# A change to a kernel

A Trainium2 kernel in raw Bass. Each change is traced through the code before it is run; then its result is given, and at the end why.

## The kernel

This version passes the check below. Parts that the changes do not touch are left out, as marked.

~~~python
from contextlib import ExitStack
import math
import concourse.bass as bass
from concourse import mybir
P = 128
F32 = mybir.dt.float32
BF16 = mybir.dt.bfloat16
U32 = mybir.dt.uint32
ALU = mybir.AluOpType
ACT = mybir.ActivationFunctionType
AX_X = mybir.AxisListType.X
def hybrid_block_kernel(nc, t, out):
    B, S, C = t["L0_attn_a_x"].shape
    T = B * S
    NT = T // P
    NCH, CT = 4, NT // 4
    CW = CT * P
    BPC = CW // S
    DI, NS = t["L0_attn_a_A_log"].shape
    KC = t["L0_attn_a_conv_w"].shape[1]
    NE, _, FI = t["L0_ffn_We1"].shape
    NI = FI // P
    RH = t["L0_ffn_Wr1"].shape[1]
    NH, HD = 16, C // 16
# ... lines 25 to 31 stand in the diff
            return ctx.enter_context(nc.sbuf_tensor(name, shape, dt))
        def sem(name):
            return ctx.enter_context(nc.semaphore(name))
        bank = [ctx.enter_context(nc.psum_tensor(f"bank{i}", [P, 512], F32)) for i in range(8)]
        X = sb("X", [P, NT, C])
        D = sb("D", [P, NT, C])
        U = sb("U", [P, NT, C])
        SQ = sb("SQ", [P, NT * C])
        xT = SQ
        arena = sb("arena", [P, 4 * 2 * T])
        ident = sb("ident", [P, P])
# ... lines 43 to 50 stand in the diff
        st_mean = sb("st_mean", [P, NT])
        st_sd = sb("st_sd", [P, NT])
        st_r = sb("st_r", [P, NT])
# ... lines 54 to 64 stand in the diff
        nw = sb("nw", [P, 1])
        nb = sb("nb", [P, 1])
        cw = sb("cw", [P, 2, KC])
# ... lines 68 to 72 left out
        conv = sb("conv", [P, 2, 2, CW])
        BCs = sb("BCs", [P, T], BF16)
        bcr = sb("bcr", [P, 2, CW])
        bcm = sb("bcm", [P, 2, CW], BF16)
        NR = 4
        decay = sb("decay", [P, NR, BPC, S])
        xpad_f = xpad[:].rearrange("p s h b t -> p (s h b t)")
# ... lines 80 to 115 stand in the diff
        cmask_f = arena[:, 9760:9760 + P]
        bqk_r = arena[0:1, 8704:9728].rearrange("p (h d) -> p h d", d=32)
        one1 = sb("one1", [1, 1])
# ... lines 119 to 131 left out
        yat = conv_f[:, 2 * S:4 * S].rearrange("p (s q h d) -> p s q h d", s=2, q=QT, h=NH)
        yT = conv_f[:, 4 * S:6 * S].rearrange("p (s t) -> p s t", s=2)
        ld_x = sem("ld_x")
        ld_a = sem("ld_a")
# ... lines 136 to 141 stand in the diff
        st_cp = sem("st_cp")
        st_const = sem("st_const")
        st_A = sem("st_A")
        st_rope = sem("st_rope")
        st_bq = sem("st_bq")
# ... lines 147 to 149 left out
        def chunk(c, n=CT):
            return bass.ds(c * n, n)
        def cols(c, n=CW):
            return bass.ds(c * n, n)
        def bcast(ap, n):
            return ap.unsqueeze(ap.ndim).broadcast_to(list(ap.shape) + [n])
        act_steps = sem("act_steps")
        def apart(a):
            a.sem_inc(act_steps, 1)
        LN = {k: {q: sem(f"{k}_{q}") for q in ("m", "c", "q", "v", "s", "r")} for k in ("ln0", "ln1", "lnf0", "lnb", "lnf1")}
        def ln_vector(v, k, src, dst):
            s = LN[k]
            nc.vector.tensor_reduce(st_sum[:], src, AX_X, ALU.add).then_inc(s["m"], 1)
            v.wait_ge(s["m"], 1)
            nc.vector.tensor_scalar(st_mean[:], st_sum[:], 1.0 / C, None, ALU.mult).then_inc(s["m"], 1)
# ... lines 165 to 180 left out
        m1_st, m1_tr, m1_xn, m1_xz, m1_xe, m1_ze, m1_cd, m1_cv, m1_xc = (
            sem("m1_" + q) for q in ("st", "tr", "xn", "xz", "xe", "ze", "cd", "cv", "xc"))
        m2_mm, m2_ab, m2_ex, m2_re, m2_hi, m2_r, m2_md, m2_st, m2_ln = (
# ... lines 184 to 240 stand in the diff
            for n in range(NT):
                nc.vector.max(top8[:, n, :], gate[:, n, :]).then_inc(f["g"], 1)
            g[0] += NT
            for n in range(NT):
# ... lines 245 to 337 stand in the diff
        def s_bank(s, u):
            return bank[(SU * s + u) % 4]
        def t_bank(u):
# ... lines 341 to 344 left out
        def probsT(g, kt):
            qw = S - kt * P
            at = 0 if kt == 0 else GH * S
            return PT[:, g % 2, at:at + GH * qw].rearrange("p (j q) -> p j q", q=qw)
        def attention_scalar(a):
            f = AS
            ln_scalar(a, "lnb", D)
            def exps(b, s, g):
                a.wait_ge(f["t"], b * 3 * NG + 3 * g + 3)
                for r, (qt, j0, nj) in enumerate(HQ):
                    a.wait_ge(f["m"], b * 3 * NG + 3 * g + r + 1)
                    kw = (qt + 1) * P
                    for j in range(nj):
                        last = nc.scalar.activation(probs(s, g, qt)[:, j0 + j, :],
                                                    s_bank(s, KU + 3 * g + r)[:, j * kw:(j + 1) * kw], ACT.Exp,
                                                    bias=ngm[:, g % 2, qt, j0 + j:j0 + j + 1])
# ... lines 361 to 386 left out
        def attention_vector(v):
            f = AS
            ln_vector(v, "lnb", X[:], D[:])
            def maxima(b, s, g):
                v.wait_ge(f["se"], b * SU + 3 * g + 3)
                for r, (qt, j0, nj) in enumerate(HQ):
                    v.wait_ge(f["s"], b * 3 * NG + 3 * g + r + 1)
                    sc = s_bank(s, KU + 3 * g + r)[:].rearrange("p (j k) -> p j k", j=nj)
# ... lines 395 to 449 left out
        def attention_tensor(pe):
# ... lines 451 to 482 left out
            def o_transposes(b, s, g):
# ... lines 484 to 486 left out
                for qt in range(QT):
                    at = (g % 2) * S + qt * P
# ... lines 489 to 548 left out
        def _(sp):
# ... lines 550 to 552 left out
            def load(key, s, dst, src, **how):
                sp.dma_start(dst, src, **how).then_inc(s, 16)
                n_ld[key] += 16
            def rows(v):
                return v.rearrange("(a n) -> a n", a=1)
# ... lines 558 to 568 left out
            load("a", ld_a, Am[:], t["L0_attn_a_A_log"].rearrange("(h p) n -> p h n", h=2))
            load("a", ld_a, wout_n, t["L0_attn_a_W_out"])
            load("a", ld_a, sel_f, t["c_sel"])
            sp.wait_ge(st_wbc, 1)
# ... lines 573 to 608 stand in the diff
            nc.gpsimd.memset(xpad[:], 0.0).then_inc(st_zero, 1)
            nc.gpsimd.memset(decay[:, :, :, 0:1], 0.0).then_inc(st_zero, 1)
            pool.wait_ge(st_wbc, 1)
# ... lines 612 to 618 stand in the diff
            pool.wait_ge(ld_b, LOADED_B)
            nc.gpsimd.tensor_copy(cmask[:].rearrange("p (j k) -> p j k", k=P),
                                  cmask_f.unsqueeze(1).broadcast_to([P, 512 // P, P])).then_inc(st_const, 1)
# ... lines 622 to 628 stand in the diff
                cos, sin = rope[0:p, 0, :, :], rope[0:p, 1, :, :]
                for first, second, op in ((0, 1, ALU.subtract), (1, 0, ALU.add)):
                    nc.gpsimd.tensor_tensor(wa, pair[:, :, :, first], cos, ALU.mult).then_inc(st_rope, 1)
                    nc.gpsimd.tensor_tensor(wb, pair[:, :, :, second], sin, ALU.mult).then_inc(st_rope, 1)
# ... lines 633 to 637 left out
            with pool.Fori(0, NCH) as c:
                for n in range(NS):
                    pool.wait_ge(m3_cs, c * NS + n + 1 + 2)
                    for h in range(2):
                        k = 2 * n + h
                        pool.wait_ge(m3_sc, c * 2 * NS + k + 1 + NR)
                        nc.gpsimd.tensor_tensor(hst[:, k % NR, :], hst[:, k % NR, :], Csb[:, n % 2, :],
                                                ALU.mult).then_inc(m3_hc, 1)
            pool.wait_ge(m3_x, 2 * NCH)
            nc.gpsimd.memset(arena[:, 0:8192], 0.0).then_inc(st_qz, 1)
# ... lines 648 to 653 stand in the diff
            act.sem_inc(m1_ze, 2)
            act.sem_inc(m1_xc, 4)
# ... lines 656 to 664 stand in the diff
            ln_scalar(act, "ln0", U)
            ln_scalar(act, "ln1", D)
            act.wait_ge(ld_a, LOADED_A)
# ... lines 668 to 690 left out
            with act.Fori(0, NCH // 2) as i:
                for s in range(2):
                    c = 2 * i + s
                    for h in range(2):
                        act.wait_ge(m2_mm, 3 * c + h + 1)
                        apart(act)
                        nc.scalar.activation(dt_[:, h, cols(c)], bank[2 * s + h][:], ACT.Abs,
                                             bias=bdt[:, h:h + 1]).then_inc(m2_ab, 1)
# ... lines 699 to 727 left out
        def _(v):
            v.sem_inc(m1_cv, 4)
            v.sem_inc(m2_re, 4)
            v.sem_inc(m2_r, 2)
# ... lines 732 to 741 stand in the diff
            ln_vector(v, "ln0", X[:], U[:])
            nc.vector.tensor_tensor(U[:], U[:], bcast(st_r[:], C), ALU.mult).then_inc(LN["ln0"]["r"], 1)
# ... lines 744 to 752 stand in the diff
            with v.Fori(0, NCH // 2) as i:
                for s in range(2):
# ... lines 755 to 792 left out
            with v.Fori(0, NCH) as c:
# ... lines 794 to 827 left out
                nc.vector.tensor_tensor(U[:, chunk(c), :], bank[6][:].rearrange("p (n c) -> p n c", c=C),
                                        U[:, chunk(c), :], ALU.add).then_inc(m3_x, 1)
                v.wait_ge(m3_x, 2 * c + 1)
                nc.vector.tensor_tensor(X[:, chunk(c), :], X[:, chunk(c), :], U[:, chunk(c), :], ALU.add)\
# ... lines 832 to 838 stand in the diff
        @block.tensor
# ... lines 840 to 848 stand in the diff
            pe.wait_ge(ld_a, LOADED_A)
            for e in range(4):
                last = nc.tensor.transpose(bank[0][:, e * P:(e + 1) * P], win_n[:, e, :], ident[:])
            last.then_inc(st_tr, 1)
# ... lines 853 to 856 left out
            last.then_inc(st_tr, 1)
            for d in range(2):
                nc.tensor.transpose(bank[2][:, d * P:(d + 1) * P], wbc_n[:, d * P:(d + 1) * P], ident[:])
            for d in range(2):
# ... lines 861 to 867 stand in the diff
            for g in range(2 * NG):
# ... lines 869 to 875 stand in the diff
                    c = 2 * i + s
                    pe.wait_ge(m1_st, c + 1)
                    for n in range(CT):
# ... lines 879 to 909 left out
            with pe.Fori(0, NCH) as c:
                def spread(n):
                    for what, (s_free, need, s_done) in enumerate(
                            ((m3_b, c * 2 * NS + 2 * n + 2, m3_bb), (m3_cs, c * NS + n + 1, m3_cb))):
                        pe.wait_ge(s_free, need)
                        col = what * NS + n
# ... lines 916 to 942 left out
_OUTS = [((8, 256, 128), "float32")]
def _constants():
    import numpy as np
    P, NS, NE, NH, HD = 128, 16, 8, 16, 8
# ... lines 947 to 949 left out
    theta = 1.0 / 10000.0 ** (np.arange(0, HD, 2, dtype=np.float32) / HD)
    ang = np.arange(NH, dtype=np.float32)[:, None] * theta[None, :].astype(np.float32)
    scale = np.concatenate([np.full((NH, 1), 1.0 / np.sqrt(HD)), np.ones((NH, 1))])
# ... lines 953 to 959 stand in the diff
    import concourse.bacc as _bacc
    from concourse import mybir as _mybir
# ... lines 962 to 968 left out
    shape, dtype = _OUTS[0]
# ... lines 970 to 973 left out
~~~

## The check

Each version is built for the chip and then run in the instruction-level simulator with its race detector on. The run must end, and the outputs must be finite and agree with the reference within bounds. A version can fail by a data race, a semaphore race, a deadlock, NaN or inf, wrong values, a read of memory that it has not written, or a refusal by the build. The simulator fills memory that was never written with NaN and refuses most reads of bytes that still belong to an earlier tile.

## Change 1, to the kernel above

~~~diff
--- before.py
+++ after.py
@@ -25,7 +25,6 @@
     NG, GH = 4, 4
     QT = S // P
     EPS = 1e-5
-    NX = NE + 1
     assert C == P and DI == 2 * P and BPC == 2 and QT == 2 and NG * GH == NH
     with ExitStack() as ctx:
         def sb(name, shape, dt=F32):
@@ -43,8 +42,6 @@
         identb = sb("identb", [P, P], BF16)
         sel = sb("sel", [P, 2 * NS], BF16)
         cmask = sb("cmask", [P, 512], BF16)
-        iota = sb("iota", [P, NE])
-        rope = sb("rope", [P, 2, 2 * NH, HD // 2])
         stage = sb("stage", [P, 2, CT, C])
         xnT = sb("xnT", [P, 2, CW])
         st_sum = sb("st_sum", [P, NT])
@@ -54,11 +51,12 @@
         def part(k):
             return arena[:, k * 2 * T:(k + 1) * 2 * T].rearrange("p (h t) -> p h t", h=2)
         xc, zs, dt_, dtx = part(0), part(1), part(2), part(3)
-        w_nat = sb("w_nat", [P, 4 * C + 2 * DI + DI + DI])
+        w_nat = sb("w_nat", [P, 4 * C + 2 * DI + DI + DI + P])
         win_n = w_nat[:, 0:512].rearrange("p (e d) -> p e d", e=4)
         wdt_n = w_nat[:, 512:1024].rearrange("p (e d) -> p e d", e=2)
         wbc_n = w_nat[:, 1024:1280]
         wout_n = w_nat[:, 1280:1536]
+        NX = NE + 1
         winT = sb("winT", [P, 4, P])
         wdtT = sb("wdtT", [P, 2, 2, P])
         wboT = sb("wboT", [P, 4, P])
@@ -80,36 +78,72 @@
         inp = xpad_f[:, 0:NR * CW].rearrange("p (s t) -> p s t", s=NR)
         hst = conv[:].rearrange("p s h t -> p (s h) t")
         Csb = bcr
-        ybuf = sb("ybuf", [P, 2, CW])
-        w1 = sb("w1", [P, NX, FI])
-        w2 = sb("w2", [P, NX, NI, C])
-        b1n = sb("b1n", [NX * NI, P])
-        b1T = sb("b1T", [P, NX * NI])
-        b2r = sb("b2r", [NX, C])
+        ybuf = xnT
+        NB, UB = -(-((2 * T + NE * (P - 1)) // P) // 4) * 4, 4
+        EW = FI + NI + NI * C + C
+        SW = C + 1
+        w1 = sb("w1", [P, FI])
+        w2 = sb("w2", [P, NI, C])
+        bs2 = sb("bs2", [P, C])
+        we = sb("we", [P, NE, EW])
+        b1n = w_nat[0:NX * NI, 1536:1536 + P]
+        b1s = sb("b1s", [P, NI])
         wr1 = sb("wr1", [P, RH])
         wr2 = sb("wr2", [RH, NE])
         br1 = sb("br1", [RH, 1])
         br2 = sb("br2", [P, NE])
         r1 = ybuf[0:RH, :, :]
-        gate = sb("gate", [P, NT, NE])
-        gex = sb("gex", [P, NT, NE])
+        tri = sb("tri", [P, P])
+        ones = sb("ones", [P, P])
+        iota = sb("iota", [P, NB])
+        iotaP = sb("iotaP", [P, NT])
+        fresh = sb("fresh", [P, NE, NT])
+        dest = sb("dest", [P, 2, NT])
+        gate = w_nat[:, 0:128].rearrange("p (n e) -> p n e", n=NT)
+        gex = w_nat[:, 128:256].rearrange("p (n e) -> p n e", n=NT)
         gmx = sb("gmx", [P, NT])
         gsum = sb("gsum", [P, NT])
         top8 = sb("top8", [P, NT, 8])
         idx8 = sb("idx8", [P, NT, 8], U32)
         idxf = sb("idxf", [P, NT, 2])
         wk = sb("wk", [P, 4, NT])
-        pick = sb("pick", [P, 2, NT, NE])
-        wts = sb("wts", [P, NT, NX])
-        wst = sb("wst", [P, 2, CT, NX])
-        wtT = w_nat[0:NX, 0:2 * CW].rearrange("p (s t) -> p s t", s=2)
-        acc = bcr[:].rearrange("p s (n c) -> p s n c", c=C)
-        hT = arena[:, 8192:12288].rearrange("p (s i t) -> p s i t", s=2, i=NI)
+        pick = w_nat[:, 1216:1472].rearrange("p (q n e) -> p q n e", q=2, n=NT)
+        both = w_nat[:, 256:384].rearrange("p (n e) -> p n e", n=NT)
+        tot = w_nat[:, 512:640].rearrange("p (e n) -> p e n", e=NE)
+        run = w_nat[:, 640:768].rearrange("p (e n) -> p e n", e=NE)
+        more = w_nat[:, 768:896].rearrange("p (e n) -> p e n", e=NE)
+        nblk = sb("nblk", [P, NE])
+        endb = sb("endb", [P, NE])
+        begb = sb("begb", [P, NE])
+        posn = w_nat[:, 384:512].rearrange("p (n e) -> p n e", n=NT)
+        slotf = sb("slotf", [P, 2, NT])
+        slot = sb("slot", [P, 2, NT], U32)
+        past = w_nat[:, 896:1216].rearrange("p (b e) -> p b e", b=NB)
+        ebf = sb("ebf", [P, NB])
+        eb = sb("eb", [P, NB], mybir.dt.int32)
+        hole = sb("hole", [P, SW])
+        pay = arena[:, 8192:8192 + 2 * NT * SW].rearrange("p (q n w) -> p q n w", q=2, n=NT)
+        yin = arena[:, 8192:8192 + 2 * NT * C].rearrange("p (q n c) -> p q n c", q=2, n=NT)
+        at = 8192 + 2 * NT * SW
+        wst = arena[:, at:at + 2 * EW].rearrange("p (s w) -> p s w", s=2)
+        at += 2 * EW
+        xrow = arena[:, at:at + UB * SW].rearrange("p (s w) -> p s w", s=UB)
+        at += UB * SW
+        xbT = arena[:, at:at + UB * P].rearrange("p (s w) -> p s w", s=UB)
+        assert at + UB * P <= 16384
+        hbT = conv[:].rearrange("p s h t -> p (s h t)").rearrange("p (s i t) -> p s i t", s=UB, i=NI)
+        hsT = [decay[:].rearrange("p r b t -> p (r b t)").rearrange("p (i t) -> p i t", i=NI),
+               xpad_f[:, 0:NI * CW].rearrange("p (i t) -> p i t", i=NI)]
+        yrow = bcr[:].rearrange("p s t -> p (s t)")[:, 0:UB * C].rearrange("p (s c) -> p s c", s=UB)
+        drow = sb("drow", [P, UB], U32)
+        slots = [nc.dram_tensor(f"slots{k}", [NB * P, SW], F32).ap() for k in range(2)]
+        results = nc.dram_tensor("results", [2 * T, C], F32).ap()
         wat = sb("wat", [P, 3 * C])
         ra = arena[:, 8192:8320].rearrange("p (h i) -> p h i", h=2 * NH)
         rb = arena[:, 8320:8448].rearrange("p (h i) -> p h i", h=2 * NH)
         wqk = sb("wqk", [P, 2 * NH, 32])
-        bat = sb("bat", [1, 2 * C])
+        bat = arena[0:1, 9888:9888 + 2 * C]
+        rope = arena[:, 10144:10400].rearrange("p (q h i) -> p q h i", q=2, h=2 * NH)
         bra = arena[0:1, 8448:8576].rearrange("p (h i) -> p h i", h=2 * NH)
         brb = arena[0:1, 8576:8704].rearrange("p (h i) -> p h i", h=2 * NH)
         sel_f = arena[:, 9728:9728 + 2 * NS]
@@ -136,6 +170,7 @@
         ld_f = sem("ld_f")
         ld_b = sem("ld_b")
         n_ld = {"x": 0, "a": 0, "f": 0, "b": 0}
+        st_hole = sem("st_hole")
         st_zero = sem("st_zero")
         st_wbc = sem("st_wbc")
         st_tr = sem("st_tr")
@@ -184,57 +219,114 @@
             sem("m2_" + q) for q in ("mm", "ab", "ex", "re", "hi", "r", "md", "st", "ln"))
         m3_dt, m3_dx, m3_a, m3_bb, m3_cb, m3_cs, m3_b, m3_sc, m3_hc, m3_ns, m3_ya, m3_y, m3_o, m3_x = (
             sem("m3_" + q) for q in ("dt", "dx", "a", "bb", "cb", "cs", "b", "sc", "hc", "ns", "ya", "y", "o", "x"))
-        FS = [{q: sem(f"f{k}_{q}") for q in ("st", "tr", "xt", "r1", "r1s", "lg", "g", "ga", "ws", "wt", "wc",
-                                             "bp", "l1", "h", "l2", "acc", "x")} for k in range(2)]
+        FS = {q: sem(f"f_{q}") for q in (
+            "st", "tr", "xt", "r1", "r1s", "lg", "g", "ge", "ga", "mk", "pf", "ix", "eb", "py", "sc",
+            "l1", "h", "l2", "x", "ld", "bt", "bx", "wc", "b1", "bh", "b2", "by", "bd", "so", "yl", "dn")}
+        RUN = dict(st=NCH, tr=NCH, xt=NCH, r1=NCH, r1s=NCH, lg=NCH, g=2 * NT + 26, ge=2, ga=2, mk=1, pf=2, ix=1, eb=1,
+                   py=4, sc=16 * 2 * NT, l1=NCH * NI, h=NCH * NI, l2=NCH, x=NCH + 1, ld=16 * NB, bt=NB, bx=NB, wc=NB,
+                   b1=NB, bh=NB, b2=NB, by=NB, bd=NB, so=16 * NB, yl=16 * 2 * NCH, dn=2 * NT)
+        holes = sem("holes")
         AS = {q: sem(f"a_{q}") for q in ("st", "tr", "ln", "q", "k", "v", "ve", "s", "m", "se", "t", "te", "o", "oe",
                                          "ot", "rd", "y", "yt", "ye", "p", "x", "xb")}
         def ffn_scalar(a, k, ln):
-            f = FS[k]
+            f = FS
             ln_scalar(a, ln, D)
             with a.Fori(0, NCH // 2) as i:
                 for s in range(2):
                     c = 2 * i + s
-                    a.wait_ge(f["tr"], c + 1 + 2)
+                    a.wait_ge(f["tr"], c + 1 + 2 + k * RUN["tr"])
                     apart(a)
                     nc.scalar.activation(xT[:, cols(c)], bank[6 + s][:], ACT.Copy).then_inc(f["xt"], 1)
-                    a.wait_ge(f["r1"], c + 1)
+                    a.wait_ge(f["r1"], c + 1 + k * RUN["r1"])
                     nc.scalar.activation(r1[:, s, :], bank[4 + s][0:RH, :], ACT.Relu,
                                          bias=br1[:, 0:1]).then_inc(f["r1s"], 1)
-            a.wait_ge(f["g"], GATE_EXP)
+            a.wait_ge(f["ge"], 1 + k * RUN["ge"])
             nc.scalar.activation(gex[:], gex[:], ACT.Exp).then_inc(f["ga"], 1)
-            a.wait_ge(f["g"], GATE_DIFF)
+            a.wait_ge(f["ge"], 2 + k * RUN["ge"])
             nc.scalar.activation(wk[:, 1, :], wk[:, 0, :], ACT.Exp, scale=1.0 / 2).then_inc(f["ga"], 1)
             with a.Fori(0, NCH // 2) as i:
                 for s in range(2):
                     c = 2 * i + s
-                    for e in range(NX):
-                        a.wait_ge(f["l2"], c * NX + e + 1)
-                        for b in range(NI):
-                            a.wait_ge(f["l1"], c * NX * NI + e * NI + b + 1)
-                            nc.scalar.activation(hT[:, (s + e) % 2, b, :], bank[b][:], ACT.Silu,
-                                                 bias=b1T[:, e * NI + b:e * NI + b + 1]).then_inc(f["h"], 1)
-        GATE_EXP, GATE_DIFF = 3, 4 + 2 + 2 * NT + 1
+                    a.wait_ge(f["l2"], c + 1 + k * RUN["l2"])
+                    for b in range(NI):
+                        a.wait_ge(f["l1"], c * NI + b + 1 + k * RUN["l1"])
+                        nc.scalar.activation(hsT[s][:, b, :], bank[b][:], ACT.Silu,
+                                             bias=b1s[:, b:b + 1]).then_inc(f["h"], 1)
+            def x_out(n, u):
+                a.wait_ge(f["bt"], n + u + 1 + UB + k * RUN["bt"])
+                nc.scalar.activation(xbT[:, u, :], bank[u % 2][:, 0:P], ACT.Copy).then_inc(f["bx"], 1)
+            def hidden(n, u):
+                a.wait_ge(f["wc"], n + u + 1 + k * RUN["wc"])
+                a.wait_ge(f["b1"], n + u + 1 + k * RUN["b1"])
+                for b in range(NI):
+                    last = nc.scalar.activation(hbT[:, u, b, :], bank[2 + u % 2][:, b * P:(b + 1) * P], ACT.Silu,
+                                                bias=wst[:, u % 2, FI + b:FI + b + 1])
+                last.then_inc(f["bh"], 1)
+            with a.Fori(0, NB // UB) as i:
+                n = i * UB
+                x_out(n, 0)
+                x_out(n, 1)
+                hidden(n, 0)
+                x_out(n, 2)
+                x_out(n, 3)
+                hidden(n, 1)
+                hidden(n, 2)
+                hidden(n, 3)
+        def ffn_pool(p, k):
+            f = FS
+            p.wait_ge(LN["lnf0" if k == 0 else "lnf1"]["r"], 1)
+            for q in range(2):
+                nc.gpsimd.tensor_tensor(pay[:, q, :, 0:C], D[:], bcast(st_r[:], C), ALU.mult).then_inc(f["py"], 1)
+                nc.gpsimd.tensor_copy(pay[:, q, :, C], dest[:, q, :]).then_inc(f["py"], 1)
+            p.wait_ge(holes, 16 * 2)
+            p.wait_ge(f["py"], 4 + k * RUN["py"])
+            p.wait_ge(f["ix"], 1 + k * RUN["ix"])
+            for n in range(NT):
+                for q in range(2):
+                    nc.gpsimd.indirect_dma_start(slots[k], bass.IndirectOffsetOnAxis(ap=slot[:, q, n:n + 1], axis=0),
+                                                 pay[:, q, n, :], None).then_inc(f["sc"], 16)
+            with p.Fori(0, NB // UB) as i:
+                for u in range(UB):
+                    n = i * UB + u
+                    p.wait_ge(f["by"], n + 1 + UB + k * RUN["by"])
+                    nc.gpsimd.indirect_dma_start(results, bass.IndirectOffsetOnAxis(ap=drow[:, u:u + 1], axis=0),
+                                                 yrow[:, u, :], None, bounds_check=2 * T - 1,
+                                                 oob_is_err=False).then_inc(f["so"], 16)
+        def ffn_sync(sp, k):
+            f = FS
+            sp.wait_ge(f["sc"], 16 * 2 * NT + k * RUN["sc"])
+            with sp.Fori(0, NB // UB) as i:
+                for u in range(UB):
+                    n = i * UB + u
+                    sp.wait_ge(f["bt"], n + 1 + k * RUN["bt"])
+                    sp.wait_ge(f["bd"], n + 1 + k * RUN["bd"])
+                    sp.dma_start(xrow[:, u, :], slots[k][bass.ds(n * P, P), :]).then_inc(f["ld"], 16)
+            sp.wait_ge(f["so"], 16 * NB + 16 * UB + k * RUN["so"])
+            yv = results.rearrange("(q n p) c -> p q n c", q=2, p=P)
+            for c in range(NCH):
+                for q in range(2):
+                    sp.dma_start(yin[:, q, c * CT:(c + 1) * CT, :],
+                                 yv[:, q, c * CT:(c + 1) * CT, :]).then_inc(f["yl"], 16)
         def ffn_vector(v, k, ln):
-            f = FS[k]
+            f = FS
             ln_vector(v, ln, X[:], D[:])
             with v.Fori(0, NCH // 2) as i:
                 for s in range(2):
                     c = 2 * i + s
-                    v.wait_ge(f["tr"], c + 1)
+                    v.wait_ge(f["tr"], c + 1 + k * RUN["tr"])
                     nc.vector.tensor_tensor(stage[:, s, :, :], D[:, chunk(c), :], bcast(st_r[:, chunk(c)], C),
                                             ALU.mult).then_inc(f["st"], 1)
-            g = [0]
+            g = [k * RUN["g"]]
             def then(ins):
                 ins.then_inc(f["g"], 1)
                 g[0] += 1
                 v.wait_ge(f["g"], g[0])
             logits = bank[2][:, 0:NT * NE].rearrange("p (n e) -> p n e", e=NE)
-            v.wait_ge(f["lg"], NCH)
+            v.wait_ge(f["lg"], NCH + k * RUN["lg"])
             then(nc.vector.tensor_tensor(gate[:], logits, br2[:].unsqueeze(1).broadcast_to([P, NT, NE]), ALU.add))
             then(nc.vector.tensor_reduce(gmx[:], gate[:], AX_X, ALU.max))
-            then(nc.vector.tensor_tensor(gex[:], gate[:], bcast(gmx[:], NE), ALU.subtract))
-            assert g[0] == GATE_EXP
-            v.wait_ge(f["ga"], 1)
+            nc.vector.tensor_tensor(gex[:], gate[:], bcast(gmx[:], NE), ALU.subtract).then_inc(f["ge"], 1)
+            v.wait_ge(f["ga"], 1 + k * RUN["ga"])
             then(nc.vector.tensor_reduce(gsum[:], gex[:], AX_X, ALU.add))
             then(nc.vector.reciprocal(gmx[:], gsum[:]))
             then(nc.vector.tensor_tensor(gate[:], gex[:], bcast(gmx[:], NE), ALU.mult))
@@ -245,93 +337,165 @@
                 v.wait_ge(f["g"], g[0] - NT + n + 1)
                 nc.vector.max_index(idx8[:, n, :], top8[:, n, :], gate[:, n, :]).then_inc(f["g"], 1)
             g[0] += NT
-            then(nc.vector.tensor_tensor(wk[:, 0, :], top8[:, :, 1], top8[:, :, 0], ALU.subtract))
-            assert g[0] == GATE_DIFF
+            nc.vector.tensor_tensor(wk[:, 0, :], top8[:, :, 1], top8[:, :, 0], ALU.subtract).then_inc(f["ge"], 1)
+            v.wait_ge(f["g"], g[0])
             then(nc.vector.tensor_copy(idxf[:], idx8[:, :, 0:2]))
-            v.wait_ge(f["ga"], 2)
+            for q in range(2):
+                nc.vector.tensor_tensor(pick[:, q, :, :], iota[:, 0:NE].unsqueeze(1).broadcast_to([P, NT, NE]),
+                                        bcast(idxf[:, :, q], NE), ALU.is_equal).then_inc(f["g"], 1)
+            g[0] += 2
+            v.wait_ge(f["g"], g[0])
+            nc.vector.tensor_tensor(both[:], pick[:, 0, :, :], pick[:, 1, :, :], ALU.add).then_inc(f["mk"], 1)
+            v.wait_ge(f["ga"], 2 + k * RUN["ga"])
             then(nc.vector.tensor_scalar(wk[:, 2, :], wk[:, 1, :], 1.0, None, ALU.add))
             then(nc.vector.reciprocal(wk[:, 3, :], wk[:, 2, :]))
             then(nc.vector.tensor_tensor(wk[:, 2, :], wk[:, 3, :], wk[:, 1, :], ALU.mult))
+            v.wait_ge(f["pf"], 2 + k * RUN["pf"])
+            then(nc.vector.tensor_copy(tot[:], bank[7][:, 0:NT * NE].rearrange("p (n e) -> p e n", e=NE)))
+            then(nc.vector.tensor_tensor_scan(run[:].rearrange("p e n -> p (e n)"),
+                                              fresh[:].rearrange("p e n -> p (e n)"),
+                                              tot[:].rearrange("p e n -> p (e n)"), 0.0, ALU.mult, ALU.add))
+            then(nc.vector.tensor_tensor(more[:], run[:, :, NT - 1:NT].broadcast_to([P, NE, NT]),
+                                         iotaP[:].unsqueeze(1).broadcast_to([P, NE, NT]), ALU.is_gt))
+            then(nc.vector.tensor_reduce(nblk[:], more[:], AX_X, ALU.add))
+            then(nc.vector.tensor_tensor_scan(endb[:], ones[:, 0:NE], nblk[:], 0.0, ALU.mult, ALU.add))
+            then(nc.vector.tensor_tensor(begb[:], endb[:], nblk[:], ALU.subtract))
+            then(nc.vector.tensor_tensor(run[:], run[:], tot[:], ALU.subtract))
+            then(nc.vector.scalar_tensor_tensor(out=more[:], in0=bcast(begb[:], NT), scalar=float(P), in1=run[:],
+                                                op0=ALU.mult, op1=ALU.add))
+            then(nc.vector.tensor_tensor(posn[:], bank[6][:, 0:NT * NE].rearrange("p (n e) -> p n e", e=NE),
+                                         more[:].rearrange("p e n -> p n e"), ALU.add))
             for q in range(2):
-                then(nc.vector.tensor_tensor(pick[:, q, :, :], iota[:].unsqueeze(1).broadcast_to([P, NT, NE]),
-                                             bcast(idxf[:, :, q], NE), ALU.is_equal))
-                then(nc.vector.tensor_tensor(pick[:, q, :, :], pick[:, q, :, :], bcast(wk[:, 3 - q, :], NE), ALU.mult))
-            then(nc.vector.tensor_tensor(wts[:, :, 0:NE], pick[:, 0, :, :], pick[:, 1, :, :], ALU.add))
-            with v.Fori(0, NCH // 2) as i:
-                for s in range(2):
-                    c = 2 * i + s
-                    nc.vector.tensor_copy(wst[:, s, :, :], wts[:, chunk(c), :]).then_inc(f["ws"], 1)
-                    for e in range(NX):
-                        b = 4 + (s + e) % 2
-                        v.wait_ge(f["l2"], c * NX + e + 1 + 2)
-                        if e == 0:
-                            nc.vector.tensor_tensor(acc[:, s, :, :], bank[b][:].rearrange("p (n c) -> p n c", c=C),
-                                                    X[:, chunk(c), :], ALU.add).then_inc(f["acc"], 1)
-                            continue
-                        v.wait_ge(f["acc"], c * NX + e + 2)
-                        for n in range(CT):
-                            last = nc.vector.scalar_tensor_tensor(
-                                out=acc[:, s, n, :], in0=bank[b][:, n * C:(n + 1) * C],
-                                scalar=wst[:, s, n, e - 1:e], in1=acc[:, s, n, :], op0=ALU.mult, op1=ALU.add)
-                        last.then_inc(f["acc"], 1)
-                    v.wait_ge(f["wt"], c + 1)
-                    nc.vector.tensor_copy(wtT[:, s, :], bank[7][0:NX, :]).then_inc(f["wc"], 1)
-                    v.wait_ge(f["bp"], c + 1)
-                    v.wait_ge(f["acc"], c * NX + NX + 2)
-                    nc.vector.tensor_tensor(X[:, chunk(c), :], acc[:, s, :, :],
-                                            bank[6][:].rearrange("p (n c) -> p n c", c=C), ALU.add).then_inc(f["x"], 1)
+                nc.vector.tensor_tensor(pick[:, q, :, :], pick[:, q, :, :], posn[:], ALU.mult).then_inc(f["g"], 1)
+            g[0] += 2
+            v.wait_ge(f["g"], g[0])
+            then(nc.vector.tensor_reduce(slotf[:], pick[:], AX_X, ALU.add))
+            nc.vector.tensor_copy(slot[:], slotf[:]).then_inc(f["ix"], 1)
+            then(nc.vector.tensor_tensor(past[:], endb[:].unsqueeze(1).broadcast_to([P, NB, NE]), bcast(iota[:], NE),
+                                         ALU.is_le))
+            then(nc.vector.tensor_reduce(ebf[:], past[:], AX_X, ALU.add))
+            then(nc.vector.tensor_scalar(ebf[:], ebf[:], NE - 1.0, float(EW), ALU.min, ALU.mult))
+            nc.vector.tensor_copy(eb[:], ebf[:]).then_inc(f["eb"], 1)
+            for c in range(NCH):
+                v.wait_ge(f["l2"], c + 1 + 2 + k * RUN["l2"])
+                nc.vector.tensor_tensor(X[:, c * CT:(c + 1) * CT, :], bank[4 + c % 2][:].rearrange("p (n c) -> p n c", c=C),
+                                        X[:, c * CT:(c + 1) * CT, :], ALU.add).then_inc(f["x"], 1)
+            v.wait_ge(f["x"], NCH + 2 + k * RUN["x"])
+            nc.vector.tensor_tensor(X[:], X[:], bs2[:].unsqueeze(1).broadcast_to([P, NT, C]), ALU.add)\
+                .then_inc(f["x"], 1)
+            flat = we[:].rearrange("p e w -> p (e w)")
+            def weights(n, u):
+                v.wait_ge(f["b2"], n + u + 1 + k * RUN["b2"])
+                v.wait_ge(f["by"], n + u + 3 + k * RUN["by"])
+                col = v.value_load(eb[0:1, bass.ds(n + u, 1)], min_val=0, max_val=(NE - 1) * EW)
+                nc.vector.tensor_copy(wst[:, u % 2, :], flat[:, bass.ds(col, EW)]).then_inc(f["wc"], 1)
+            def where(n, u):
+                v.wait_ge(f["so"], 16 * (n + u + 1) + k * RUN["so"])
+                v.wait_ge(f["ld"], 16 * (n + u + 1) + k * RUN["ld"])
+                nc.vector.tensor_copy(drow[:, u:u + 1], xrow[:, u, C:SW]).then_inc(f["bd"], 1)
+            def result(n, u):
+                v.wait_ge(f["b2"], n + u + 1 + 2 + k * RUN["b2"])
+                nc.vector.tensor_tensor(yrow[:, u, :], bank[4 + u % 2][:, 0:C], wst[:, u % 2, EW - C:EW], ALU.add)\
+                    .then_inc(f["by"], 1)
+            v.wait_ge(f["eb"], 1 + k * RUN["eb"])
+            with v.Fori(0, NB // UB) as i:
+                n = i * UB
+                weights(n, 0)
+                weights(n, 1)
+                for u in range(UB):
+                    where(n, u)
+                result(n, 0)
+                weights(n, 2)
+                result(n, 1)
+                weights(n, 3)
+                result(n, 2)
+                result(n, 3)
+            v.wait_ge(f["yl"], 16 * 2 * NCH + k * RUN["yl"])
+            v.wait_ge(f["x"], NCH + 2 + 1 + k * RUN["x"])
+            for q in range(2):
+                if q:
+                    v.wait_ge(f["dn"], NT + k * RUN["dn"])
+                for n in range(NT):
+                    nc.vector.scalar_tensor_tensor(out=X[:, n, :], in0=yin[:, q, n, :], scalar=wk[:, 3 - q, n:n + 1],
+                                                   in1=X[:, n, :], op0=ALU.mult, op1=ALU.add).then_inc(f["dn"], 1)
+            v.wait_ge(f["dn"], 2 * NT + k * RUN["dn"])
+            assert g[0] == (k + 1) * RUN["g"]
         def ffn_tensor(pe, k):
-            f = FS[k]
+            f = FS
             with pe.Fori(0, NCH // 2) as i:
                 for s in range(2):
                     c = 2 * i + s
-                    pe.wait_ge(f["st"], c + 1)
-                    pe.wait_ge(f["xt"], c + 1)
+                    pe.wait_ge(f["st"], c + 1 + k * RUN["st"])
+                    pe.wait_ge(f["xt"], c + 1 + k * RUN["xt"])
                     for n in range(CT):
                         last = nc.tensor.transpose(bank[6 + s][:, n * P:(n + 1) * P], stage[:, s, n, :], ident[:])
                     last.then_inc(f["tr"], 1)
-                    pe.wait_ge(f["xt"], c + 1 + 2)
+                    pe.wait_ge(f["xt"], c + 1 + 2 + k * RUN["xt"])
                     nc.tensor.matmul(bank[4 + s][0:RH, :], wr1[:], xT[:, cols(c)], start=True, stop=True)\
                         .then_inc(f["r1"], 1)
-                    pe.wait_ge(f["r1s"], c + 1)
+                    pe.wait_ge(f["r1s"], c + 1 + k * RUN["r1s"])
                     for n in range(CT):
                         last = nc.tensor.matmul(bank[2][:, bass.ds(c * (CT * NE) + n * NE, NE)],
                                                 r1[:, s, n * P:(n + 1) * P], wr2[:], start=True, stop=True)
                     last.then_inc(f["lg"], 1)
-            def layer1(c, s, e):
+            def shared1(c):
                 for b in range(NI):
-                    pe.wait_ge(f["h"], c * NX * NI + e * NI + b + 1)
-                    nc.tensor.matmul(bank[b][:], w1[:, e, b * P:(b + 1) * P], xT[:, cols(c)],
+                    pe.wait_ge(f["h"], c * NI + b + 1 + k * RUN["h"])
+                    nc.tensor.matmul(bank[b][:], w1[:, b * P:(b + 1) * P], xT[:, c * CW:(c + 1) * CW],
                                      start=True, stop=True).then_inc(f["l1"], 1)
-            def layer2(c, s, e):
-                pe.wait_ge(f["h"], c * NX * NI + e * NI + NI + NI)
-                pe.wait_ge(f["acc"], c * NX + e + 1)
+            def shared2(c):
+                pe.wait_ge(f["h"], c * NI + NI + NI + k * RUN["h"])
+                pe.wait_ge(f["x"], c + 1 + k * RUN["x"])
                 for n in range(CT):
                     for b in range(NI):
-                        last = nc.tensor.matmul(bank[4 + (s + e) % 2][:, n * C:(n + 1) * C],
-                                                hT[:, (s + e) % 2, b, n * P:(n + 1) * P], w2[:, e, b, :],
+                        last = nc.tensor.matmul(bank[4 + c % 2][:, n * C:(n + 1) * C],
+                                                hsT[c % 2][:, b, n * P:(n + 1) * P], w2[:, b, :],
                                                 start=(b == 0), stop=(b == NI - 1))
                 last.then_inc(f["l2"], 1)
-            pe.wait_ge(f["g"], GATE_EXP)
-            with pe.Fori(0, NCH // 2) as i:
-                for s in range(2):
-                    c = 2 * i + s
-                    layer1(c, s, 0)
-                    for e in range(1, NX):
-                        layer1(c, s, e)
-                        layer2(c, s, e - 1)
-                    layer2(c, s, NX - 1)
-                    pe.wait_ge(f["ws"], c + 1)
-                    pe.wait_ge(f["wc"], c + 1)
-                    for n in range(CT):
-                        last = nc.tensor.transpose(bank[7][0:NX, n * P:(n + 1) * P], wst[:, s, n, :], ident[:])
-                    last.then_inc(f["wt"], 1)
-                    pe.wait_ge(f["wc"], c + 1 + 1)
-                    pe.wait_ge(f["x"], c + 1)
-                    for n in range(CT):
-                        last = nc.tensor.matmul(bank[6][:, n * C:(n + 1) * C], wtT[:, s, n * P:(n + 1) * P], b2r[:],
-                                                start=True, stop=True)
-                    last.then_inc(f["bp"], 1)
+            pe.wait_ge(f["mk"], 1 + k * RUN["mk"])
+            flat = both[:].rearrange("p n e -> p (n e)")
+            nc.tensor.matmul(bank[6][:, 0:NT * NE], tri[:], flat, start=True, stop=True).then_inc(f["pf"], 1)
+            nc.tensor.matmul(bank[7][:, 0:NT * NE], ones[:], flat, start=True, stop=True).then_inc(f["pf"], 1)
+            shared1(0)
+            for c in range(1, NCH):
+                shared1(c)
+                shared2(c - 1)
+            shared2(NCH - 1)
+            pe.wait_ge(f["h"], NCH * NI + NI + k * RUN["h"])
+            def turn(n, u):
+                pe.wait_ge(f["ld"], 16 * (n + u + 1) + k * RUN["ld"])
+                pe.wait_ge(f["bx"], n + u + 1 + k * RUN["bx"])
+                nc.tensor.transpose(bank[u % 2][:, 0:P], xrow[:, u, 0:C], ident[:]).then_inc(f["bt"], 1)
+            def layer1(n, u):
+                pe.wait_ge(f["wc"], n + u + 1 + k * RUN["wc"])
+                pe.wait_ge(f["bx"], n + u + 1 + 2 + k * RUN["bx"])
+                pe.wait_ge(f["bh"], n + u + 1 + k * RUN["bh"])
+                for b in range(NI):
+                    last = nc.tensor.matmul(bank[2 + u % 2][:, b * P:(b + 1) * P], wst[:, u % 2, b * P:(b + 1) * P],
+                                            xbT[:, u, :], start=True, stop=True)
+                last.then_inc(f["b1"], 1)
+            def layer2(n, u):
+                pe.wait_ge(f["bh"], n + u + 1 + 2 + k * RUN["bh"])
+                pe.wait_ge(f["by"], n + u + 3 + k * RUN["by"])
+                for b in range(NI):
+                    at = FI + NI + b * C
+                    last = nc.tensor.matmul(bank[4 + u % 2][:, 0:C], hbT[:, u, b, :], wst[:, u % 2, at:at + C],
+                                            start=(b == 0), stop=(b == NI - 1))
+                last.then_inc(f["b2"], 1)
+            with pe.Fori(0, NB // UB) as i:
+                n = i * UB
+                turn(n, 0)
+                turn(n, 1)
+                layer1(n, 0)
+                turn(n, 2)
+                turn(n, 3)
+                layer1(n, 1)
+                layer2(n, 0)
+                layer1(n, 2)
+                layer2(n, 1)
+                layer1(n, 3)
+                layer2(n, 2)
+                layer2(n, 3)
         KU = QU = NG // 2
         SU, TU = KU + 3 * NG, QU + 3 * NG
         HQ = [(0, 0, GH), (1, 0, GH // 2), (1, GH // 2, GH // 2)]
@@ -573,36 +737,50 @@
             for q in range(3):
                 load("a", ld_a, wbc_n[32 * q:32 * q + NS, :], t["L0_attn_a_W_B"])
                 load("a", ld_a, wbc_n[32 * q + NS:32 * q + 2 * NS, :], t["L0_attn_a_W_C"])
-            load("f", ld_f, w1[:, 0, :], t["L0_ffn_Ws1"])
-            load("f", ld_f, w1[:, 1:NX, :], t["L0_ffn_We1"].rearrange("e c i -> c e i"))
-            load("f", ld_f, w2[:, 0, :, :], t["L0_ffn_Ws2"].rearrange("(i p) c -> p i c", p=P))
-            for e in range(NE):
-                load("f", ld_f, w2[:, 1 + e, :, :], t["L0_ffn_We2"][e].rearrange("(i p) c -> p i c", p=P))
+            sp.wait_ge(st_hole, 2)
+            for k in range(2):
+                sp.dma_start(slots[k].rearrange("(b p) w -> p b w", p=P),
+                             hole[:].unsqueeze(1).broadcast_to([P, NB, SW])).then_inc(holes, 16)
+            load("f", ld_f, w1[:], t["L0_ffn_Ws1"])
+            load("f", ld_f, w2[:], t["L0_ffn_Ws2"].rearrange("(i p) c -> p i c", p=P))
+            load("f", ld_f, bs2[:], t["L0_ffn_bs2"].partition_broadcast(P))
             load("f", ld_f, b1n[0:NI, :], t["L0_ffn_bs1"].rearrange("(i p) -> i p", p=P))
             load("f", ld_f, b1n[NI:NX * NI, :], t["L0_ffn_be1"].rearrange("e (i p) -> (e i) p", p=P))
-            load("f", ld_f, b2r[0:NE, :], t["L0_ffn_be2"])
-            load("f", ld_f, b2r[NE:NX, :], rows(t["L0_ffn_bs2"]))
+            load("f", ld_f, we[:, :, 0:FI], t["L0_ffn_We1"].rearrange("e c i -> c e i"))
+            for e in range(NE):
+                load("f", ld_f, we[:, e, FI + NI:EW - C].rearrange("p (i c) -> p i c", c=C),
+                     t["L0_ffn_We2"][e].rearrange("(i p) c -> p i c", p=P))
+                load("f", ld_f, we[:, e, EW - C:EW], t["L0_ffn_be2"][e].partition_broadcast(P))
             load("f", ld_f, wr1[:], t["L0_ffn_Wr1"])
             load("f", ld_f, wr2[:], t["L0_ffn_Wr2"])
             load("f", ld_f, br1[:], t["L0_ffn_br1"].rearrange("(p a) -> p a", a=1))
             load("f", ld_f, br2[:], t["L0_ffn_br2"].partition_broadcast(P))
             load("f", ld_f, iota[:], t["c_iota"].partition_broadcast(P))
+            load("f", ld_f, iotaP[:], t["c_iotaP"].partition_broadcast(P))
+            load("f", ld_f, fresh[:], t["c_fresh"].partition_broadcast(P))
+            load("f", ld_f, dest[:], t["c_dest"])
+            load("f", ld_f, tri[:], t["c_tri"])
             load("b", ld_b, wat[:], t["L0_attn_b_W_attn"])
-            load("b", ld_b, rope[:], t["c_rope"].partition_broadcast(P))
-            load("b", ld_b, bat[:], rows(t["L0_attn_b_b_attn"])[:, 0:2 * C])
+            load("b", ld_b, rope, t["c_rope"].partition_broadcast(P))
+            load("b", ld_b, bat, rows(t["L0_attn_b_b_attn"])[:, 0:2 * C])
             load("b", ld_b, bv[:], t["L0_attn_b_b_attn"][2 * C:3 * C].partition_broadcast(P))
             load("b", ld_b, bpj[:], t["L0_attn_b_b_proj"].partition_broadcast(P))
             load("b", ld_b, wpj[:], t["L0_attn_b_W_proj"])
             load("b", ld_b, cmask_f, t["c_mask"])
+            ffn_sync(sp, 0)
+            ffn_sync(sp, 1)
             ov = out.rearrange("b (q p) c -> p (b q) c", p=P)
             for c in range(NCH):
-                sp.wait_ge(FS[1]["x"], c + 1 + 1)
+                sp.wait_ge(FS["dn"], NT + (c + 1) * CT + RUN["dn"])
                 sp.dma_start(ov[:, c * CT:(c + 1) * CT, :], X[:, c * CT:(c + 1) * CT, :]).then_inc(s_out, 16)
             sp.wait_ge(s_out, 16 * NCH)
         LOADED_A, LOADED_F, LOADED_B = n_ld["a"], n_ld["f"], n_ld["b"]
         @block.gpsimd
         def _(pool):
             pool.sem_inc(m3_hc, 4)
+            pool.sem_inc(FS["so"], 16 * UB)
+            nc.gpsimd.memset(hole[:, 0:C], 0.0).then_inc(st_hole, 1)
+            nc.gpsimd.memset(hole[:, C:SW], float(4 * T)).then_inc(st_hole, 1)
             nc.gpsimd.memset(wbc_n, 0.0).then_inc(st_wbc, 1)
             nc.gpsimd.memset(eps_t[:], EPS).then_inc(st_zero, 1)
             nc.gpsimd.memset(one_t[:], 1.0).then_inc(st_zero, 1)
@@ -612,7 +790,7 @@
             nc.gpsimd.memset(wqk[:], 0.0).then_inc(st_zero, 1)
             nc.gpsimd.memset(bqk_r, 0.0).then_inc(st_zero, 1)
             nc.gpsimd.memset(one1[:], 1.0).then_inc(st_zero, 1)
-            nc.gpsimd.memset(wts[:, :, NE:NX], 1.0).then_inc(st_zero, 1)
+            nc.gpsimd.memset(ones[:], 1.0).then_inc(st_zero, 1)
             pool.wait_ge(ld_a, LOADED_A)
             nc.gpsimd.tensor_copy(identb[:], ident[:]).then_inc(st_const, 1)
             nc.gpsimd.tensor_copy(sel[:], sel_f).then_inc(st_const, 1)
@@ -622,7 +800,7 @@
             pool.wait_ge(ld_b, LOADED_B)
             n = 0
             for w, wa, wb, o in ((wat[:, 0:2 * C], ra, rb, wqk[:, :, 0:HD]),
-                                 (bat[:], bra, brb, bqk_r[:, :, 0:HD])):
+                                 (bat, bra, brb, bqk_r[:, :, 0:HD])):
                 p = w.shape[0]
                 pair = w.rearrange("p (h i two) -> p h i two", h=2 * NH, two=2)
                 turned = o.rearrange("p h (i two) -> p h i two", two=2)
@@ -648,6 +826,8 @@
             nc.gpsimd.memset(va, 0.0).then_inc(st_qz, 1)
             pool.wait_ge(st_qz, 2)
             nc.gpsimd.memset(va[:, :, :, :, HD:HD + 1], 1.0).then_inc(st_qz, 1)
+            ffn_pool(pool, 0)
+            ffn_pool(pool, 1)
         @block.scalar
         def _(act):
             act.sem_inc(m1_xe, 4)
@@ -656,9 +836,10 @@
             act.sem_inc(m2_ab, 4)
             act.sem_inc(m2_hi, 2)
             act.sem_inc(m3_cs, 2)
-            for k in range(2):
-                act.sem_inc(FS[k]["xt"], 2)
-                act.sem_inc(FS[k]["h"], NI)
+            act.sem_inc(FS["xt"], 2)
+            act.sem_inc(FS["h"], NI)
+            act.sem_inc(FS["bx"], 2)
+            act.sem_inc(FS["bh"], 2)
             act.sem_inc(AS["se"], 4)
             act.sem_inc(AS["oe"], 1)
             act.wait_ge(st_zero, 8)
@@ -732,10 +913,9 @@
             v.sem_inc(m3_sc, NR)
             v.sem_inc(m3_b, 4)
             v.sem_inc(m3_ya, 2)
-            for k in range(2):
-                v.sem_inc(FS[k]["acc"], 2)
-                v.sem_inc(FS[k]["wc"], 1)
-                v.sem_inc(FS[k]["x"], 1)
+            v.sem_inc(FS["x"], 2)
+            v.sem_inc(FS["by"], UB)
+            v.sem_inc(FS["bd"], UB)
             v.sem_inc(AS["te"], 2)
             v.sem_inc(AS["x"], 1)
             v.wait_ge(ld_x, 16 * NCH)
@@ -744,9 +924,13 @@
             v.wait_ge(LN["ln0"]["r"], 2)
             ln_vector(v, "ln1", U[:], D[:])
             for n, dst in enumerate((winT[:].rearrange("p a b -> p (a b)"), wdtT[:].rearrange("p a b c -> p (a b c)"),
-                                     wboT[:].rearrange("p a b -> p (a b)"), b1T[:])):
+                                     wboT[:].rearrange("p a b -> p (a b)"))):
                 v.wait_ge(st_tr, n + 1)
                 nc.vector.tensor_copy(dst, bank[n][:, 0:dst.shape[1]]).then_inc(st_cp, 1)
+            v.wait_ge(st_tr, 4)
+            nc.vector.tensor_copy(b1s[:], bank[3][:, 0:NI]).then_inc(st_cp, 1)
+            nc.vector.tensor_copy(we[:, :, FI:FI + NI], bank[3][:, NI:NX * NI].rearrange("p (e i) -> p e i", i=NI))\
+                .then_inc(st_cp, 1)
             v.wait_ge(st_bq, 1)
             nc.vector.tensor_copy(bqk[:], bank[4][:, 0:2 * NG]).then_inc(st_bqc, 1)
             v.wait_ge(ld_a, LOADED_A)
@@ -832,7 +1016,6 @@
                     .then_inc(m3_x, 1)
             v.wait_ge(m3_x, 2 * NCH)
             ffn_vector(v, 0, "lnf0")
-            v.wait_ge(FS[0]["x"], NCH + 1)
             v.wait_ge(st_qz, 3)
             attention_vector(v)
             ffn_vector(v, 1, "lnf1")
@@ -840,9 +1023,10 @@
         def _(pe):
             pe.sem_inc(m1_tr, 2)
             pe.sem_inc(m3_ns, NR)
-            for k in range(2):
-                pe.sem_inc(FS[k]["tr"], 2)
-                pe.sem_inc(FS[k]["l2"], 2)
+            pe.sem_inc(FS["tr"], 2)
+            pe.sem_inc(FS["l2"], 2)
+            pe.sem_inc(FS["bt"], UB)
+            pe.sem_inc(FS["b2"], 2)
             pe.sem_inc(AS["t"], 6)
             pe.sem_inc(AS["o"], 2)
             pe.sem_inc(AS["ot"], 2)
@@ -861,7 +1045,7 @@
                 last = nc.tensor.transpose(bank[2][:, (2 + d) * P:(3 + d) * P], wout_n[:, d * P:(d + 1) * P], ident[:])
             last.then_inc(st_tr, 1)
             pe.wait_ge(ld_f, LOADED_F)
-            nc.tensor.transpose(bank[3][:, 0:NX * NI], b1n[:], ident[0:NX * NI, 0:NX * NI]).then_inc(st_tr, 1)
+            nc.tensor.transpose(bank[3][:, 0:NX * NI], b1n, ident[0:NX * NI, 0:NX * NI]).then_inc(st_tr, 1)
             pe.wait_ge(st_const, 3)
             pe.wait_ge(st_rope, 12)
             pe.wait_ge(st_zero, 8)
@@ -869,7 +1053,7 @@
                 last = nc.tensor.matmul(bank[4][:, g:g + 1], bqk_r[:, GH * g:GH * (g + 1), :], one1[:],
                                         start=True, stop=True)
             last.then_inc(st_bq, 1)
-            pe.wait_ge(st_cp, 4)
+            pe.wait_ge(st_cp, 5)
             pe.wait_ge(st_bqc, 1)
             with pe.Fori(0, NCH // 2) as i:
                 for s in range(2):
@@ -953,7 +1137,11 @@
     rope = np.stack([np.tile(f(ang), (2, 1)) * scale for f in (np.cos, np.sin)]).astype(np.float32)
     return {
         "c_ident": np.eye(P, dtype=np.float32), "c_sel": sel, "c_mask": mask,
-        "c_rope": rope, "c_iota": np.arange(NE, dtype=np.float32),
+        "c_rope": rope, "c_iota": np.arange(40, dtype=np.float32),
+        "c_iotaP": P * np.arange(16, dtype=np.float32),
+        "c_fresh": np.tile((np.arange(16) > 0).astype(np.float32), (NE, 1)),
+        "c_dest": (k[:, None, None] + P * np.arange(32).reshape(2, 16)[None]).astype(np.float32),
+        "c_tri": (k[:, None] < k[None, :]).astype(np.float32),
     }
 def kernel(**inputs):
     import numpy as _np
~~~

### Trace

1. The diff by hunk.
- NX moves. `rope` leaves its own buffer and `iota` now has NB columns; `w_nat` gains P columns.
- Buffers: `ybuf = xnT`; expert weights go in `we`; router scratch goes in `w_nat`; `pay`, `yin`, `wst`, `xrow`, `xbT` go in `arena` from 8192. `hbT` is in `conv`, `hsT` in `decay` and `xpad`, `yrow` in `bcr`. DRAM gains `slots` and `results`.
- Semaphores: one `FS` with `RUN` offsets, plus `holes` and `st_hole`.
- FFN: router, slot assignment, scatter, 40 expert blocks, scatter back, weighted add, on all five queues.
- Loads, memsets, initial increments, `st_cp` 4 to 5, output waits and constants follow.

2. Sizes. S=256, T=2048, NT=16, CW=512. The old `hT` view (4096 columns over 2·NI·512) gives NI=4, FI=512. NB = 5112//128 = 39, rounded to 40; `c_iota` has 40 entries. EW = 512+4+512+128 = 1156, SW = 129. Added floats are about 10281 (9248 of them `we`), removed about 10756, so SBUF shrinks. In `arena`: pay 8192–12320, wst to 14632, xrow to 15148, xbT to 15660, below 16384. `past` takes 320 columns, 896–1216; `pick` ends at 1472. `b1n` takes 1536–1664, the new end of `w_nat`. All fit.

3. Are setup values in `arena` overwritten early? `sel_f` ends at 9760, `cmask_f` at 9888, `bat` at 10144, `rope` at 10400: disjoint. PE waits `st_rope` 12 and `st_const` 3 before `st_bq`, and m1 follows `st_bqc`, so the mixer's writes to `dt_` come later. Where `va` lies is left out; nothing printed puts it in a newly used region.

4. Does `g` match its constant? Single `then` calls: 2 before `ge`, 3 after, idxf 1, wk 3, nine from `tot` to `posn`, `slotf`, `past` and two `ebf`, which is 22; the two paired loops give 4, so 26, plus 2·NT. `RUN["g"]` agrees. Also agreeing: `py` 4, `ge` 2, `x` NCH+1, `l1` 16, `dn` 32.

5. Is the slot arithmetic right? `tri` with `k[:, None] < k[None, :]` gives an exclusive prefix over partitions, and `ones` the totals. The scan restarts where `fresh` is 0. `more` counts multiples of 128 below the total, hence ceil blocks. `past` counts experts with `endb <= b`, the expert of block b; min 7 times 1156 keeps `col + EW` at or below 9248. `dest` is p+128(16q+n), matching `"(q n p) c"`. Holes carry 8192, above the bound 4095, and are skipped. Every result row is written once.

6. PSUM in the shared part. PE reaches `pf` after `xt` waits through c=3 (value 6), so banks 6 and 7 have been evacuated. Bank 2 logits are read before `mk`, so `shared1` may overwrite them. `shared2(2)` waits `x` ≥ 3: 2 initial plus chunk 0's add. In run 1 it waits 8 where run 0 left 7. These close.

7. The block loop for deadlock. PE: turn 0, turn 1, layer1 0, turn 2, turn 3, layer1 1, layer2 0, layer1 2. Layer1 2 needs `wc` 3; `weights(n,2)` needs `b2` 3 (layer2 0) and `by` 5 (result 0), and vector runs result 0 first. Layer1 3 likewise needs result 1 after layer2 1. Scalar's `x_out` 2 needs only turn 2, which needs `bx` 3. In trip 1 `where(4,0)` needs `so` 80, from the scatter after result 0. Trip 9 repeats this. No cycle.

8. Engine buffers in that loop. `wst` slot 0 is rewritten for block 2 after layer2 0 and result 0. `hbT[u]` is rewritten after `wc`, hence after layer2 two blocks earlier. Bank 4 for block 2 waits `by` 5. `xbT` is reused after all four hidden steps. Each closes by engine-attached increments.

9. The DMA counts. Sync issues `sp.dma_start(xrow[:, u, :], slots[k][...]).then_inc(f["ld"], 16)` after `bt` ≥ m+1 and `bd` ≥ m+1, both starting at UB=4. So m=0,1,2,3 pass at once and four loads are in flight on one semaphore. PE's turn 0 waits `ld` ≥ 16, turn 1 waits 32; `where` uses the same thresholds. Can load 1's increments meet the wait for 16? Nothing makes load 1 wait for load 0. The Trainium skill's DMA page says completion is not FIFO per issuing engine, and that two in-flight DMAs sharing a semaphore can pass such a wait before the earlier one has landed. So turn 0 may read `xrow[:, 0, :]` while its load is still writing.

10. Does another wait cover it? Turn 0's other wait is `bx` 1, met initially. `where(n,0)` has `so` 16, met by pool's initial 64. Neither involves load 0. A middle trip, m=20: load 21 can be issued once turn 17 and its `where` are done, before load 20 lands. The same ambiguity holds in both runs.

11. The scatter back. `where(4,0)` waits `so` ≥ 80 for scatter 0, then rewrites `drow` column 0; result 4 then rewrites `yrow` slot 0. Pool issues scatters 0 to 3 as `by` rises, with no `so` wait between them, so several can be in flight. Increments from scatter 1 can help meet 80 while scatter 0 still reads `yrow[:, 0, :]`. This is the same form of fault.

12. The other DMA waits. `holes` 32, `sc` 512, `yl` 128 and the `so` wait before `yin` use full totals for a run, so any completion order satisfies them soundly. The earlier kernel's printed DMA waits (`ld_x`, `LOADED_A`, `LOADED_F`, `LOADED_B`, `s_out` at the end) are full totals too, so they do not rely on the in-order premise of steps 9 and 11.

13. Weighing. Arithmetic, banks, space and engine handshakes close. What remains is partial counts on `ld` and `so` while several DMAs are outstanding; the `ld` wait of the first block turn comes first. The pattern is in the code on every schedule, while stale data appears only on some. Forecast: the run is expected to be refused for a semaphore race on `ld`. The doubt is whether the detector takes DMAs of one queue as ordered, which would let it pass.

Verdict before the run: it fails with a semaphore race (chance of passing: 39 in 100).

### Result

The version failed with a semaphore race.

~~~text
SemaphoreRace: DVE (I-2855) waits for semaphore $198 f_ld >= 16, which can be met by SP (I-134) (incremented it to 16) and also by SP (I-167) (incremented it to 64): on hardware the wait may pass after either.
~~~

## Trying a fix

Step 9 found this fault: DVE I-2855 is where(0,0), waiting for f_ld >= 16; SP I-134 brings f_ld to 16, and I-167 to 64, the count after four loads. Each slot u needs its own ld semaphore. Step 11's shared so count gets the same cure.

~~~diff
--- before.py
+++ after.py
@@ -222,8 +222,10 @@
         FS = {q: sem(f"f_{q}") for q in (
             "st", "tr", "xt", "r1", "r1s", "lg", "g", "ge", "ga", "mk", "pf", "ix", "eb", "py", "sc",
-            "l1", "h", "l2", "x", "ld", "bt", "bx", "wc", "b1", "bh", "b2", "by", "bd", "so", "yl", "dn")}
+            "l1", "h", "l2", "x", "bt", "bx", "wc", "b1", "bh", "b2", "by", "bd", "yl", "dn")}
         RUN = dict(st=NCH, tr=NCH, xt=NCH, r1=NCH, r1s=NCH, lg=NCH, g=2 * NT + 26, ge=2, ga=2, mk=1, pf=2, ix=1, eb=1,
-                   py=4, sc=16 * 2 * NT, l1=NCH * NI, h=NCH * NI, l2=NCH, x=NCH + 1, ld=16 * NB, bt=NB, bx=NB, wc=NB,
-                   b1=NB, bh=NB, b2=NB, by=NB, bd=NB, so=16 * NB, yl=16 * 2 * NCH, dn=2 * NT)
+                   py=4, sc=16 * 2 * NT, l1=NCH * NI, h=NCH * NI, l2=NCH, x=NCH + 1, ld=16 * (NB // UB), bt=NB, bx=NB, wc=NB,
+                   b1=NB, bh=NB, b2=NB, by=NB, bd=NB, so=16 * (NB // UB), yl=16 * 2 * NCH, dn=2 * NT)
+        for q in ("ld", "so"):
+            FS[q] = [sem(f"f_{q}{u}") for u in range(UB)]
         holes = sem("holes")
         AS = {q: sem(f"a_{q}") for q in ("st", "tr", "ln", "q", "k", "v", "ve", "s", "m", "se", "t", "te", "o", "oe",
@@ -292,5 +294,5 @@
                     nc.gpsimd.indirect_dma_start(results, bass.IndirectOffsetOnAxis(ap=drow[:, u:u + 1], axis=0),
                                                  yrow[:, u, :], None, bounds_check=2 * T - 1,
-                                                 oob_is_err=False).then_inc(f["so"], 16)
+                                                 oob_is_err=False).then_inc(f["so"][u], 16)
         def ffn_sync(sp, k):
             f = FS
@@ -301,6 +303,7 @@
                     sp.wait_ge(f["bt"], n + 1 + k * RUN["bt"])
                     sp.wait_ge(f["bd"], n + 1 + k * RUN["bd"])
-                    sp.dma_start(xrow[:, u, :], slots[k][bass.ds(n * P, P), :]).then_inc(f["ld"], 16)
-            sp.wait_ge(f["so"], 16 * NB + 16 * UB + k * RUN["so"])
+                    sp.dma_start(xrow[:, u, :], slots[k][bass.ds(n * P, P), :]).then_inc(f["ld"][u], 16)
+            for u in range(UB):
+                sp.wait_ge(f["so"][u], 16 * (NB // UB) + 16 + k * RUN["so"])
             yv = results.rearrange("(q n p) c -> p q n c", q=2, p=P)
             for c in range(NCH):
@@ -391,6 +394,6 @@
                 nc.vector.tensor_copy(wst[:, u % 2, :], flat[:, bass.ds(col, EW)]).then_inc(f["wc"], 1)
             def where(n, u):
-                v.wait_ge(f["so"], 16 * (n + u + 1) + k * RUN["so"])
-                v.wait_ge(f["ld"], 16 * (n + u + 1) + k * RUN["ld"])
+                v.wait_ge(f["so"][u], (16 // UB) * n + 16 + k * RUN["so"])
+                v.wait_ge(f["ld"][u], (16 // UB) * n + 16 + k * RUN["ld"])
                 nc.vector.tensor_copy(drow[:, u:u + 1], xrow[:, u, C:SW]).then_inc(f["bd"], 1)
             def result(n, u):
@@ -464,5 +467,5 @@
             pe.wait_ge(f["h"], NCH * NI + NI + k * RUN["h"])
             def turn(n, u):
-                pe.wait_ge(f["ld"], 16 * (n + u + 1) + k * RUN["ld"])
+                pe.wait_ge(f["ld"][u], (16 // UB) * n + 16 + k * RUN["ld"])
                 pe.wait_ge(f["bx"], n + u + 1 + k * RUN["bx"])
                 nc.tensor.transpose(bank[u % 2][:, 0:P], xrow[:, u, 0:C], ident[:]).then_inc(f["bt"], 1)
@@ -779,5 +782,6 @@
         def _(pool):
             pool.sem_inc(m3_hc, 4)
-            pool.sem_inc(FS["so"], 16 * UB)
+            for u in range(UB):
+                pool.sem_inc(FS["so"][u], 16)
             nc.gpsimd.memset(hole[:, 0:C], 0.0).then_inc(st_hole, 1)
             nc.gpsimd.memset(hole[:, C:SW], float(4 * T)).then_inc(st_hole, 1)
~~~

Since n = 4i, the thresholds rise by 16 a trip and 160 a run. bt and bd hold back a slot's next load until both ld waits have passed; where and by do the same for scatters. The final so wait is 176 per slot, then 336. Six more semaphores must fit. Left-out attention buffers or the indirect scatters may hide another fault, but the counts close. Chance of passing: 77 in 100.

The patched version stopped with an error in the simulator.

~~~text
RuntimeError: Attempt to update semaphore #212 f_so0 in software dma but it must start at 0 and instead its value is 16
~~~

### A second try, on top of the first

The ld race is no longer reported, and another fault shows that it hid. f_so0 holds 16 when its first software DMA, Pool's scatter of slot 0, would update it, and such a semaphore must start at 0. The 16 comes from Pool's initial sem_inc; the change gave its shared so 16 * UB = 64 there, and the first try kept that start as 16 per slot. The Trainium skill's DMA page also asks for 0 at first DMA use. All four slots have the slip; no other printed DMA semaphore gets an initial increment. The repair drops the increments and lowers each so threshold by 16. where(n, u) in trip i of run 0 then waits for 16i, exactly the i earlier scatters of its slot, and nothing in trip 0. The final wait becomes 160, plus 160 in run 1. The ld waits have no initial count and stay.

~~~diff
--- before.py
+++ after.py
@@ -305,5 +305,5 @@
                     sp.dma_start(xrow[:, u, :], slots[k][bass.ds(n * P, P), :]).then_inc(f["ld"][u], 16)
             for u in range(UB):
-                sp.wait_ge(f["so"][u], 16 * (NB // UB) + 16 + k * RUN["so"])
+                sp.wait_ge(f["so"][u], 16 * (NB // UB) + k * RUN["so"])
             yv = results.rearrange("(q n p) c -> p q n c", q=2, p=P)
             for c in range(NCH):
@@ -394,5 +394,5 @@
                 nc.vector.tensor_copy(wst[:, u % 2, :], flat[:, bass.ds(col, EW)]).then_inc(f["wc"], 1)
             def where(n, u):
-                v.wait_ge(f["so"][u], (16 // UB) * n + 16 + k * RUN["so"])
+                v.wait_ge(f["so"][u], (16 // UB) * n + k * RUN["so"])
                 v.wait_ge(f["ld"][u], (16 // UB) * n + 16 + k * RUN["ld"])
                 nc.vector.tensor_copy(drow[:, u:u + 1], xrow[:, u, C:SW]).then_inc(f["bd"], 1)
@@ -782,6 +782,4 @@
         def _(pool):
             pool.sem_inc(m3_hc, 4)
-            for u in range(UB):
-                pool.sem_inc(FS["so"][u], 16)
             nc.gpsimd.memset(hole[:, 0:C], 0.0).then_inc(st_hole, 1)
             nc.gpsimd.memset(hole[:, C:SW], float(4 * T)).then_inc(st_hole, 1)
~~~

Count and thresholds drop together by 16, so each wait counts the same scatters as before. The first waits are for 0 and pass at once, as drow and yrow are then free. Run 1 starts at 160 per slot; that should be allowed, since only the first use needs 0. The simulator reached the first scatter, so the build and semaphore total hold. Later blocks, the gather from results and run 1 are still unproven. Chance of passing: 80 in 100.

The patched version passed the check.

The run confirms the `ld` and `so` splits together with the zero start, though it tested none of them alone and the patched version was not run on a chip. It cures the fault: one load and one scatter per slot, with up to four of each still open and no overlap or part of the change given up. The first forecast's "the counts close" was false for `so`, which could not start at 16. No further place to mend shows in the printed lines.

## Why change 1 failed

Where several DMAs of +16 are in flight on one semaphore, as here, an increment outside the count of a wait for at least a partial count is safe only if it is ordered after the wait or after the increments that the wait counted. Loads 1 to 3 are ordered after neither. The Trainium skill's DMA page gives the hardware ground: completion is not FIFO per issuing engine.

The earlier kernel had no such waits: its printed FFN code issued no DMA, and its printed DMA waits take full totals.

The second fault has its own rule, shown by the first try's run: a semaphore that a software DMA increments must be 0 at its first use, so free slots cannot be expressed by an initial increment. In the second try the wait's threshold starts at 0 instead. `ld` never had this slip, because its free slots are counted in `bt` and `bd`, which engines increment.

A chip could be harmed by the first fault: the page reports stale partitions in a freshly landed chunk, so `xrow` could be read early.

The trace in hindsight. The forecast was right. Step 9 decided it, with step 10 excluding a covering wait; its middle trip (load 21 after turn 17) recounts correctly.

Step 13 puts the `ld` wait of the first block turn ahead of `so`. The message names a DVE wait, so the one in `where`; step 9 gave it the same threshold of 16.

The trace missed a second fault. Steps 7, 10 and 11 took pool's initial 64 on `so` as a sound start and checked only whether the thresholds were met. The simulator refuses any start but 0 there; the first try's run met that refusal with 16 in `f_so0`. So step 13 was false where it said that only the partial counts on `ld` and `so` remained.

The doubt whether the detector takes DMAs of one queue as ordered is settled for the completion counts: it does not. Step 11's race on `so` is of the same form, but no run reported it separately; the patched version lacks it, since each slot's scatter is waited for before the next one on that semaphore. Step 3 rested partly on the left-out place of `va`, and the pass of the patched version shows no harm from it.

To carry over. When a change keeps several DMAs in flight on one semaphore and consumers wait for partial counts, check whether a later DMA's increments can meet an earlier wait; one semaphore per buffer slot, reissued only after that slot was waited for, removes the ambiguity. Check also that a semaphore incremented by software DMAs starts at 0, with free slots expressed in the thresholds or counted on semaphores that engines increment.
